# A change to a kernel

A Trainium2 kernel in raw Bass. Each change is traced through the code before it is run; then its result is given, and at the end why.

## The inputs

From the reference program:

~~~python
kernel_name = 'mk_decoder_preln_d2_seqx_r8_99a5a8'
~~~

The reference program's inputs, by name, type and shape:

~~~text
x: float32 [4, 256, 256]
ctx_2048: float32 [4, 256, 256]
itok_BxS_13_99985: int32 [4, 256]
L0_attn_Wqkv: float32 [256, 768]
L0_attn_Wo: float32 [256, 256]
L0_ffn_Wg: float32 [16, 256]
L0_ffn_W1: float32 [16, 176, 256]
L0_ffn_W3: float32 [16, 176, 256]
L0_ffn_W2: float32 [16, 256, 176]
L0_ffn_Ws1: float32 [352, 256]
L0_ffn_Ws3: float32 [352, 256]
L0_ffn_Ws2: float32 [256, 352]
L1_attn_w_qkv: float32 [768, 256]
L1_attn_w_proj: float32 [256, 256]
L1_ffn_w_gate: float32 [1024, 256]
L1_ffn_w_up: float32 [1024, 256]
L1_ffn_w_down: float32 [256, 1024]
L1_ffn_ln_weight: float32 [1024]
~~~

## The kernel

This version passes the check below. Parts that the changes do not touch are left out, as marked.

~~~python
from contextlib import ExitStack
import numpy as np
import concourse.bass as bass
from concourse import mybir
ALU = mybir.AluOpType
ACT = mybir.ActivationFunctionType
AX = mybir.AxisListType
F32 = mybir.dt.float32
F16 = mybir.dt.float16
BF16 = mybir.dt.bfloat16
I32 = mybir.dt.int32
U32 = mybir.dt.uint32
RADD = bass.bass_isa.ReduceOp.add
RMAX = bass.bass_isa.ReduceOp.max
P = 128
B, S, D = 4, 256, 256
T = B * S
KT = D // P
JT = S // P
H, HD = 16, 16
# ... lines 21 to 29 left out
HASH_TILES = E1 * F1 // P
HASH_PAIRS = HASH_TILES // 2
VOCAB = 12500
INNER = 1024
LN_EPS, RMS_EPS = 1e-5, 1e-6
ROUND = 12582912.0
# ... lines 36 to 40 left out
ITS = 2 * B
ALL_MOE = B * MOE_PAIRS
MIXED = {it: (MOE_PAIRS * (it - 2), MOE_PAIRS) for it in range(2, 2 + B)}
# ... lines 44 to 62 left out
W_SLICE = W_COLS // B
LOW_PIECE = 400
TERN = 2048
def max_bank(it, n):
    return 2 if is_mixed(it - 1) else MAX_BANKS[n % 3]
def exp_bank(it, n):
# ... lines 69 to 74 stand in the diff
    return 5 - n % 2 if n < ALL_MOE else gate_bank(n)
C_ID, C_QK, C_KQ, C_COS, C_SIN, C_SELH, C_PAD = 0, P, 2 * P, 3 * P, 3 * P + 32, 3 * P + 64, 3 * P + 80
# ... lines 77 to 102 left out
        self.sem, self.per = sem, per
    def at(self, turn, k):
        return turn * self.per + k
def decoder(nc, x, tok, w0, wg, ctxT, w1, w3, w2, tern, lnw, const, ident16, sel0, out):
    ctx = ExitStack()
    with ctx:
        cursor = [-(-nc.sbuf_base // 32) * 32]
        def sb(name, shape, dt, at=None):
# ... lines 111 to 117 left out
        def sig(name, per=1):
            return Signal(ctx.enter_context(nc.semaphore(name)), per)
        xs = sb("xs", [P, 2 * B, D], F32)
        cst = sb("cst", [P, C_COLS], F32)
        id16 = sb("id16", [P, P], F16)
# ... lines 123 to 126 left out
        half = sb("half", [P, 11], F32)
# ... lines 128 to 131 left out
        wt = sb("wt", [P, 3, TERN], F16, at=wt_at)
# ... lines 133 to 160 left out
        yr = sb("yr", [P, JT, D], F32)
        yTh = sb("yTh", [P, KT, S], F16)
# ... lines 163 to 184 left out
        qh = sb("qh", [P, JT, D], F16)
        qq = sb("qq", [P, JT, D], F16)
# ... lines 187 to 210 left out
        wms = sb("wms", [P, 5], F32)
# ... lines 212 to 215 left out
        scal = sb("scal", [P, 2], F32)
# ... lines 217 to 222 left out
        lnwb = sb("lnwb", [P, INNER], F32, at=w_at)
        fs = sb("fs", [P, 2, INNER], F32, at=w_at + 4096)
        fh = sb("fh", [P, 2, INNER], F32, at=w_at + 12288)
        fw = sb("fw", [P, 2, INNER], F32, at=w_at + 20480)
        fqT = sb("fqT", [P, 2, 8, P], F16, at=w_at + 32768)
        fsq = sb("fsq", [P, 2, INNER], BF16, at=w_at + 36864)
        ssq = sb("ssq", [P, 2], F32, at=w_at + 45056)
        sse = sb("sse", [P, 2], F32, at=w_at + 45088)
        rms = sb("rms", [P, 2], F32, at=w_at + 45120)
        ga = sb("ga", [P, 2], F32, at=w_at + 45152)
        gb = sb("gb", [P, 2], F32, at=w_at + 45184)
        gc = sb("gc", [P, 2], F32, at=w_at + 45216)
        gd = sb("gd", [P, 2], F32, at=w_at + 45248)
        gf = sb("gf", [P, 2], F32, at=w_at + 45312)
        gg = sb("gg", [P, 2, 2, JT], F32, at=w_at + 45344)
        ff = sb("ff", [P, 2, INNER], F32, at=w_at + 47424)
        fyT = sb("fyT", [P, 2, KT, S], F16, at=w_at + 45376)
        cd = sb("cd", [P, E1, KT, D], F32, at=w_at + 55616)
        ps = ctx.enter_context(nc.psum_tensor("ps", [P, 8, 512], F32))
        def bank16(n, dt=F16):
            return ps[:, n, :].bitcast(dt)
        ident = cst[:, C_ID:C_ID + P]
# ... lines 245 to 271 left out
        y_ok = sig("y_ok")
        x_ok = sig("x_ok")
        xm_ok = sig("xm_ok")
        xt_ok = sig("xt_ok")
# ... lines 276 to 281 left out
        v_ok = sig("v_ok", 2)
# ... lines 283 to 300 left out
        q_ok = sig("q_ok")
        hq_ok = sig("hq_ok")
        q_T = sig("q_T")
        q_ev = sig("q_ev")
# ... lines 305 to 315 left out
        t_scale = sig("t_scale")
        tern_q = sig("tern_q")
# ... lines 318 to 323 left out
        e_add = sig("e_add")
        e_dn = sig("e_dn")
        f_gu = sig("f_gu", 2)
        f_sil = sig("f_sil", 2)
        f_h = sig("f_h", 2)
        f_w = sig("f_w", 2)
        f_sq = sig("f_sq")
        f_p = sig("f_p")
        f_q = sig("f_q")
        f_qT = sig("f_qT", 2)
# ... lines 334 to 339 stand in the diff
        xb = xs[:, :, :].rearrange("p (b j) d -> p b j d", b=B)
# ... lines 341 to 348 stand in the diff
            order += [("head", it + 1)] * (it + 1 < B) + [("router", it - 1)] * (1 <= it <= B)
            order += [("output", it) if it < B else ("tail", it - B)]
        f_turn = {key: n for n, key in enumerate(order)}
# ... lines 352 to 358 stand in the diff
            sp.dma_start(xb[:, 0:1], x_v[:, 0:1]).then_inc(d_x.sem, 16)
            sp.dma_start(cst[:, :], const).then_inc(d_c.sem, 16)
            sp.dma_start(w0s[:, 0:KT * QKV], w0[:, 0:KT * QKV]).then_inc(d_wqkv.sem, 16)
            sp.dma_start(id16[:, :], ident16).then_inc(d_c.sem, 16)
            sp.dma_start(xb[:, 1:B], x_v[:, 1:B]).then_inc(d_rest.sem, 16)
            sp.dma_start(w0s[:, KT * QKV:2048], w0[:, KT * QKV:2048]).then_inc(d_w0.sem, 16)
# ... lines 365 to 377 left out
            for n in range(4):
                if n:
                    sp.wait_ge(tern_q.sem, n)
# ... lines 381 to 383 left out
            sp.dma_start(lnwb[:, :], lnw[None, :].to_broadcast([P, INNER])).then_inc(d_lnw.sem, 16)
            with sp.Fori(0, B) as b:
                sp.wait_ge(f_add.sem, 2 * b + 2)
# ... lines 387 to 389 left out
        def _(g):
            def rsqrt_ln(kind, b):
                ln = ln_turn[kind, b]
                g.wait_ge(moments.sem, ln + 1)
                g.tensor_tensor(ve[:, ln % 2, :], mv[:, ln % 2, :, 1], half[:, 8:10], ALU.add).then_inc(veps.sem, 1)
                g.wait_ge(veps.sem, ln + 1)
                g.tensor_tensor(rstd[:, ln % 2, :], ve[:, ln % 2, :], half[:, 0:2], ALU.pow).then_inc(rstd_ok.sem, 1)
            def split_lo(b, n):
                g.wait_ge(wst_hi.sem, wst_hi.at(b, n + 1))
                for a in range(0, W_SLICE, LOW_PIECE):
                    cols = slice(b * W_SLICE + a, b * W_SLICE + a + LOW_PIECE)
# ... lines 401 to 403 left out
            def stepped(ins):
                step[0] += 1
                ins.then_inc(p_step.sem, 1)
                g.wait_ge(p_step.sem, step[0])
            def ternary(n):
# ... lines 409 to 417 left out
                g.tensor_tensor(winv[:, ks], wms[:, ks], half[:, 2:2 + ks.stop - ks.start], ALU.pow).then_inc(t_scale.sem, 1)
                g.wait_ge(t_scale.sem, n + 1)
# ... lines 420 to 423 left out
                stepped(last)
                stepped(g.tensor_scalar(w, w, ROUND + 1.0, ROUND - 1.0, ALU.min, ALU.max))
                if n == 1:
# ... lines 427 to 432 stand in the diff
            g.memset(half[:, 10:11], RMS_EPS)
# ... lines 434 to 447 left out
            g.tensor_scalar(ch[:, :, :, :], cs[:, :, :, :], 1.0, None, ALU.mult).then_inc(c_hi.sem, 1)
# ... lines 449 to 474 left out
            rsqrt_ln("head", 6)
            ternary(2)
            rsqrt_ln("tail", 1)
# ... lines 478 to 499 stand in the diff
                pe.wait_ge(ready, value)
                for kt in range(KT):
                    for j in range(JT):
# ... lines 503 to 513 stand in the diff
                terms = [(lh, rh), (lh, rl), (ll, rh)]
                for n, (a, c) in enumerate(terms):
                    for kt in range(KT):
                        mm = pe.matmul(out_ap, a(kt), c(kt), start=(n == 0 and kt == 0), stop=(n == 2 and kt == KT - 1))
                return mm
            def unit(n):
                first = 8 * (n // 3)
                return ([first + 2 * i for i in range(4)], P) if n % 3 == 0 else \
                       ([first + 4 * (n % 3 - 1) + 2 * i for i in range(2)], S)
            def stack(it, u):
                if u == 0:
                    pe.wait_ge(qk_st.sem, qk_st.at(it, 2))
                    pe.wait_ge(v_ok.sem, v_ok.at(it, 2))
# ... lines 527 to 530 left out
                src = (qst, kst)[u % 2]
# ... lines 532 to 537 left out
            def scores_max(it, n):
# ... lines 539 to 557 left out
                first = max_bank(it, n)
                for par in range(2):
                    bank = ps[:, first + par, :].rearrange("p (h k) -> p h k", k=width)
# ... lines 561 to 640 left out
                    pe.wait_ge(f_lo.sem, f_turn["tail", it - B - 2] + 1)
# ... lines 642 to 725 left out
            def down(n):
                kind, b, p = pair_of(n)
                last = tiles_of(n) - 1
                if kind == "moe":
                    pe.wait_ge(e_hc.sem, n + 1)
                    if p == 0 and b:
                        pe.wait_ge(xm_ok.sem, b)
                    bank, first, final = 1, p == 0, n + 1 == pairs_upto(kind, b)
                else:
                    pe.wait_ge(e_hb.sem, n + 1)
                    if n == ALL_MOE:
                        pe.wait_ge(d_cd.sem, 16)
                    bank, first, final = gate_bank(n), True, True
                for par in range(last + 1):
                    w = w2f[:, (2 * p + par) * D:(2 * p + par + 1) * D] if kind == "moe" else cd[:, p, par, :]
                    for j in range(JT):
                        mm = pe.matmul(ps[:, bank, j * D:(j + 1) * D],
                                       hs[:, n % 4, par * S + j * P:par * S + (j + 1) * P], w,
                                       start=(first and par == 0 and j == 0), stop=(final and par == last),
                                       skip_group_check=True)
                mm.then_inc(e_dn.sem, 1)
            def gates(it, k):
                if k < MIXED.get(it, (0, 0))[1]:
                    gate(MIXED[it][0] + k)
# ... lines 750 to 752 left out
            def outs(it, k):
                first, count = MIXED.get(it, (0, 0))
                if k < count:
# ... lines 756 to 761 stand in the diff
                gates(it, 0)
# ... lines 763 to 768 stand in the diff
                    project(it + 1, 0)
                gates(it, 1)
                if it + 1 >= B:
                    first_turn(it + 1)
                if routes:
# ... lines 774 to 779 stand in the diff
                gates(it, 2)
# ... lines 781 to 785 left out
                outs(it, 2)
                values(it, 1)
# ... lines 788 to 793 stand in the diff
                gates(it, 4)
# ... lines 795 to 803 left out
                if it + 1 < ITS:
# ... lines 805 to 814 stand in the diff
            def phase_b0(it):
                gates(it, 7)
                turn32(o, o_ok.sem, o_ok.at(it, 2))
# ... lines 818 to 820 left out
                pe.wait_ge(f_lo.sem, f_turn["output", it] + 1)
# ... lines 822 to 837 left out
                pe.wait_ge(q_ev.sem, q_turn["context", it] + 1)
# ... lines 839 to 857 left out
                outs(it, 13)
            def phase_b1(it):
                b = it - B
# ... lines 861 to 876 stand in the diff
                gates(it, 9)
# ... lines 878 to 882 left out
                if it + 1 < ITS:
# ... lines 884 to 890 stand in the diff
                outs(it, 11)
                gates(it, 12)
# ... lines 893 to 917 left out
            for it in range(B, ITS):
# ... lines 919 to 975 stand in the diff
            first_cols = KT * QKV
# ... lines 977 to 985 stand in the diff
                if older is not None and older[0] == "moe":
                    act.wait_ge(e_b.sem, pairs_upto(*older))
                elif older is not None:
                    act.wait_ge(e_a.sem, pairs_upto(*older))
                split_hi("router" if kind == "moe" else "tail", b, yah[:, slot_of(kind, b), :, :], bank)
            def stacks(it, j):
# ... lines 992 to 996 left out
                act.activation(vts[it % 2][:, j, :, 0:HD], ps[:, 7, 0:D].rearrange("p (h c) -> p h c", h=H), ACT.Copy,
                               scale=1.0 if it < B else scalh[:, it % 2, j:j + 1]).then_inc(v_ok.sem, 1)
# ... lines 999 to 1002 left out
            def turned_queries(it, u):
# ... lines 1004 to 1006 left out
                act.activation(qTs[it % 2][:, 4 * u:4 * u + 4, :], bank16(6)[:, :].rearrange("p (a t) -> p a t", a=4),
                               ACT.Copy).then_inc(st_a.sem, 1)
# ... lines 1009 to 1013 left out
            def maxima_turned(it):
                act.wait_ge(m_T.sem, m_T.at(it, 1))
                act.activation(mT[:, :], bank16(0, BF16)[:, 0:S], ACT.Copy).then_inc(m_ok.sem, 1)
            def exponentials(it, n):
# ... lines 1018 to 1020 left out
                for par in range(2):
                    dst = pk1[n // 3][:, par, :] if n % 3 == 0 else pk0[:, n % 3 - 1, par, :]
                    act.activation(dst, ps[:, exp_bank(it, n) + par, :], ACT.Exp,
                                   scale=float(HD) ** -0.5).then_inc(p_ok.sem, 1)
# ... lines 1025 to 1032 left out
            def router_turned(b):
                act.wait_ge(cw_T.sem, b + 1)
                act.activation(cT[0:33, b * S:(b + 1) * S], bank16(0)[0:33, 0:S], ACT.Copy).then_inc(cw_ok.sem, 1)
            def slices(b, n):
# ... lines 1037 to 1040 left out
                act.activation(wh[n][:, b * W_SLICE:(b + 1) * W_SLICE], stage[:, n, :], ACT.Copy).then_inc(wst_hi.sem, 1)
            def magnitudes(n):
                act.wait_ge(d_ts.sem, 16 * (n + 1))
                cuts = (0, 768, 1536, 2048) if n == 0 else (0, 1024, 2048)
                for i, (a, z) in enumerate(zip(cuts, cuts[1:])):
                    if n or i:
                        act.wait_ge(abs_ok.sem, i + (2 * n + 1 if n else 0))
                    act.activation(absj[:, 0:z - a], tstage[:, a:z], ACT.Abs,
                                   accum_out=asum[:, i:i + 1]).then_inc(abs_ok.sem, 1)
            def silu_of(n):
# ... lines 1051 to 1053 left out
                w = tiles_of(n) * S
                act.activation(hs[:, n % 4, 0:w], ps[:, gate_bank(n), 0:w], ACT.Silu).then_inc(e_sil.sem, 1)
# ... lines 1056 to 1067 stand in the diff
                if routes:
# ... lines 1069 to 1074 stand in the diff
                if routes:
                    router_exp(it - 1)
                exponentials(it, 3)
                stacks(it + 1, 0)
# ... lines 1079 to 1088 stand in the diff
                if it == 1:
                    slices(3, 0)
# ... lines 1091 to 1093 left out
            def phase_b0(it):
# ... lines 1095 to 1110 left out
                sil(it, 11)
                sil(it, 12)
# ... lines 1113 to 1119 stand in the diff
                    router_turned(it - 1)
                if it + 1 < ITS:
# ... lines 1122 to 1128 stand in the diff
                sil(it, 12)
            act.wait_ge(d_wqkv.sem, 16)
            act.activation(w0h[:, 0:first_cols], w0s[:, 0:first_cols], ACT.Copy).then_inc(w0_hi.sem, 1)
            first_turn(0)
            act.wait_ge(d_w0.sem, 32)
            act.activation(w0h[:, first_cols:], w0s[:, first_cols:], ACT.Copy).then_inc(w0_hi.sem, 1)
# ... lines 1135 to 1142 left out
                phase_a(it)
                phase_b0(it)
# ... lines 1145 to 1185 stand in the diff
        def _(dve):
            start, count = [0], [0]
            def link(ins):
                count[0] += 1
                ins.then_inc(v_step.sem, 1)
                dve.wait_ge(v_step.sem, start[0] + count[0])
            TT, TS = dve.tensor_tensor, dve.tensor_scalar
# ... lines 1193 to 1204 left out
            def moments_of(kind, b):
                ln = ln_turn[kind, b]
                for j in range(JT):
                    last = dve.bn_stats(st[:, ln % 2, j, :], tile_of(b % B, j))
                last.then_inc(stats.sem, 1)
                dve.wait_ge(stats.sem, ln + 1)
                for j in range(JT):
                    last = dve.bn_aggr(mv[:, ln % 2, j, :], st[:, ln % 2, j, :])
                last.then_inc(moments.sem, 1)
            def normalised(kind, b, dst=y, own=True):
                ln = ln_turn[kind, b]
                dve.wait_ge(rstd_ok.sem, ln + 1)
                for j in range(JT):
                    last = TS(dst[:, j, :], tile_of(b % B, j), mv[:, ln % 2, j, 0:1], rstd[:, ln % 2, j:j + 1],
                              ALU.subtract, ALU.mult)
                last.then_inc(y_ok.sem, 1)
                if own:
                    dve.wait_ge(y_ok.sem, ln + 1)
            def tile_of(b, j):
                return xs[:, 2 * b + j, :]
# ... lines 1225 to 1265 left out
            def experts_lo(kind, b, bank):
                s = slot_of(kind, b)
                split_lo("router" if kind == "moe" else "tail", b, yal[:, s, :, :], yah[:, s, :, :], bank)
            def int8(src, scales, dst=qq, ready=q_ok):
                link(dve.tensor_reduce(am[:, 0:2], src[:, :, :], AX.X, ALU.max, apply_absolute_value=True))
                link(TS(sf[:, 0:2], am[:, 0:2], 1e-5, None, ALU.max))
                TS(sd[:, 0:2], sf[:, 0:2], 1.0 / 127.0, None, ALU.mult)
                link(dve.reciprocal(ri[:, 0:2], sf[:, 0:2]))
                link(TS(sc[:, 0:2], ri[:, 0:2], 127.0, None, ALU.mult))
                for worth, w in scales:
                    TS(worth, sd[:, 0:2], wms[:, w:w + 1], None, ALU.mult)
                for j in range(JT):
                    last = TS(qf[:, j, :], src[:, j, :], sc[:, j:j + 1], ROUND, ALU.mult, ALU.add)
                link(last)
                TS(dst[:, :, :], qf[:, :, :], -ROUND, 127.0, ALU.add, ALU.min).then_inc(ready.sem, 1)
# ... lines 1281 to 1392 left out
            def times_up(n):
# ... lines 1394 to 1397 left out
                TT(hs[:, n % 4, 0:w], hs[:, n % 4, 0:w], ps[:, up_bank(n), 0:w], ALU.mult).then_inc(e_hb.sem, 1)
            def times_share(n):
# ... lines 1400 to 1402 left out
                TT(hs[:, n % 4, 0:w], hs[:, n % 4, 0:w], ps[:, gate_bank(n), 0:w], ALU.mult).then_inc(e_hc.sem, 1)
            def own_added(n):
# ... lines 1405 to 1407 left out
                if turn:
                    dve.wait_ge(e_add.sem, turn)
# ... lines 1410 to 1414 left out
                last.then_inc(e_add.sem, 1)
                dve.wait_ge(e_add.sem, turn + 1)
            def hb(it, k):
                if k < MIXED.get(it, (0, 0))[1]:
                    times_up(MIXED[it][0] + k)
            def hc(it, k):
                if MIXED.get(it, (ALL_MOE, 0))[0] < ALL_MOE and k < MIXED[it][1]:
                    times_share(MIXED[it][0] + k)
            def own(it, k):
                first, count = MIXED.get(it, (0, 0))
                if first >= ALL_MOE and 0 < k <= count:
                    own_added(first + k - 1)
            def experts_added(b):
# ... lines 1428 to 1433 stand in the diff
                    first_weights_low(1)
# ... lines 1435 to 1443 left out
                hc(it, 0)
                if it + 1 < B:
# ... lines 1446 to 1451 stand in the diff
                    experts_lo("moe", it - 1, 0)
                hc(it, 1)
                if routes:
                    router_scores(it - 1)
# ... lines 1456 to 1461 stand in the diff
                    context_rounded(1)
                turned(it, 0)
                hc(it, 2)
                if routes:
# ... lines 1466 to 1476 stand in the diff
                low_parts(it + 1, 1)
# ... lines 1478 to 1483 stand in the diff
                    context_rounded(3)
                turned(it, 1)
# ... lines 1486 to 1491 stand in the diff
                hc(it, 6)
                own(it, 6)
                dve.wait_ge(o_ok.sem, o_ok.at(it, 2))
            def ending(it):
# ... lines 1496 to 1500 left out
                own(it, 12)
                if 2 <= it < 2 + B:
# ... lines 1503 to 1508 stand in the diff
                b = it
                split_lo("output", b, yTl[:, :, :], yTh[:, :, :])
# ... lines 1511 to 1514 left out
                TT(xj(b), xj(b), ps[:, 6, :].rearrange("p (j d) -> p j d", j=JT), ALU.add).then_inc(x_ok.sem, 1)
# ... lines 1516 to 1527 left out
                to_e4m3(qq[:, :, :].rearrange("p j d -> p (j d)"), cf[:, :, :].rearrange("p j d -> p (j d)"),
                        rA[:, :], rB[:, :]).then_inc(q_ok.sem, 1)
# ... lines 1530 to 1553 left out
                TT(xj(b), xj(b), rr[:, :, D:2 * D], ALU.add).then_inc(x_ok.sem, 1)
                dve.wait_ge(x_ok.sem, 2 * b + 2)
                hc(it, 10)
                own(it, 10)
                ending(it)
# ... lines 1559 to 1564 stand in the diff
                own(it, 7)
# ... lines 1566 to 1580 stand in the diff
                hb(it, 9)
                maximum(it + 1, 5)
                hc(it, 9)
                own(it, 9)
# ... lines 1585 to 1591 stand in the diff
            moments_of("head", 0)
# ... lines 1593 to 1613 left out
                phase_b0(it)
# ... lines 1615 to 1676 stand in the diff
            added(2 * B - 2)
            added(2 * B - 1)
# ... lines 1679 to 1713 left out
~~~

## The check

Each version is built for the chip and then run in the instruction-level simulator with its race detector on. The run must end, and the outputs must be finite and agree with the reference within bounds. A version can fail by a data race, a semaphore race, a deadlock, NaN or inf, wrong values, a read of memory that it has not written, or a refusal by the build. The simulator fills memory that was never written with NaN and refuses most reads of bytes that still belong to an earlier tile.

## Change 1, to the kernel above

~~~diff
--- before.py
+++ after.py
@@ -69,6 +69,16 @@
     return 2 if is_mixed(it) else 2 + 2 * (n % 2)
 def back_bank(it):
     return 0 if is_mixed(it) else 1
+def out_bank(it):
+    return 2 if it == ITS - 1 else 6
+def turn_bank(it):
+    return 3 if it == ITS - 1 else 7
+def ffn_banks(t, c):
+    return (4, 5) if t >= 4 and c else (6, 7)
+def ffn_turn_bank(t):
+    return 6 if t < 2 else 2
+def ffn_out_bank(t):
+    return 6 if t < 2 else 0
 def gate_bank(n):
     return 4 + n % 2 if n < ALL_MOE else (4, 5, 1)[(n - ALL_MOE) % 3]
 def up_bank(n):
@@ -334,6 +344,9 @@
         f_ev = sig("f_ev", 2)
         f_dn = sig("f_dn")
         f_add = sig("f_add")
+        fr_ok = sig("fr_ok")
+        fr_T = sig("fr_T")
+        fr_ev = sig("fr_ev")
         block = ctx.enter_context(nc.Block())
         x_v = x.rearrange("b (j p) d -> p b j d", p=P)
         out_v = out.rearrange("b (j p) d -> p b j d", p=P)
@@ -341,8 +354,9 @@
         order = [("head", 0), ("head", 1)]
         for it in range(ITS):
             order += [("router", it - 1)] * (1 <= it <= B)
+            order += [("ffn", 0), ("ffn", 1)] * (it == ITS - 1)
             order += [("context", it) if it < B else ("tail", it - B)] + [("head", it + 2)] * (it + 2 < ITS)
-        order += [("ffn", b) for b in range(B)]
+        order += [("ffn", 2), ("ffn", 3)]
         ln_turn = {key: n for n, key in enumerate(order)}
         order = [("head", 0)]
         for it in range(ITS):
@@ -352,7 +366,6 @@
         order = []
         for it in range(ITS):
             order += [("head", it + 1)] * (B <= it + 1 < ITS) + [("context", it) if it < B else ("output", it - B)]
-        order += [("ffn", b) for b in range(B)]
         q_turn = {key: n for n, key in enumerate(order)}
         @block.sync
         def _(sp):
@@ -427,6 +440,17 @@
                     g.wait_ge(lg_ok.sem, B)
                     g.wait_ge(xa_ok.sem, B)
                 g.tensor_scalar(wt0[:, :] if n == 0 else wt[:, n - 1, :], w, -ROUND, 1.0, ALU.add, ALU.mult).then_inc(tern_q.sem, 1)
+            def inner_product(t):
+                j = t % 2
+                if t >= 2:
+                    g.wait_ge(f_q.sem, t - 1)
+                for c in range(2):
+                    g.wait_ge(f_h.sem, f_h.at(t, c + 1))
+                    g.tensor_tensor(fw[:, j, c * 512:(c + 1) * 512], fh[:, j, c * 512:(c + 1) * 512],
+                                    lnwb[:, c * 512:(c + 1) * 512], ALU.mult).then_inc(f_w.sem, 1)
+                g.wait_ge(f_sq.sem, t + 1)
+                stepped(g.tensor_tensor(sse[:, j:j + 1], ssq[:, j:j + 1], half[:, 10:11], ALU.add))
+                g.tensor_tensor(rms[:, j:j + 1], sse[:, j:j + 1], half[:, 0:1], ALU.pow).then_inc(f_p.sem, 1)
             g.memset(half[:, 0:2], -0.5)
             g.memset(half[:, 2:8], -1.0)
             g.memset(half[:, 8:10], LN_EPS)
@@ -478,22 +502,18 @@
             rsqrt_ln("head", 7)
             ternary(3)
             rsqrt_ln("tail", 2)
-            rsqrt_ln("tail", 3)
             rsqrt_ln("ffn", 0)
             g.wait_ge(d_lnw.sem, 16)
-            for t in range(2 * B):
-                b, j = divmod(t, 2)
-                if j == 0 and b < B - 1:
-                    rsqrt_ln("ffn", b + 1)
-                if t >= 2:
-                    g.wait_ge(f_q.sem, t - 1)
-                for c in range(2):
-                    g.wait_ge(f_h.sem, f_h.at(t, c + 1))
-                    g.tensor_tensor(fw[:, j, c * 512:(c + 1) * 512], fh[:, j, c * 512:(c + 1) * 512],
-                                    lnwb[:, c * 512:(c + 1) * 512], ALU.mult).then_inc(f_w.sem, 1)
-                g.wait_ge(f_sq.sem, t + 1)
-                stepped(g.tensor_tensor(sse[:, j:j + 1], ssq[:, j:j + 1], half[:, 10:11], ALU.add))
-                g.tensor_tensor(rms[:, j:j + 1], sse[:, j:j + 1], half[:, 0:1], ALU.pow).then_inc(f_p.sem, 1)
+            inner_product(0)
+            rsqrt_ln("ffn", 1)
+            rsqrt_ln("tail", 3)
+            inner_product(1)
+            rsqrt_ln("ffn", 2)
+            inner_product(2)
+            inner_product(3)
+            rsqrt_ln("ffn", 3)
+            for t in range(4, 2 * B):
+                inner_product(t)
         @block.tensor
         def _(pe):
             def turn32(src, ready, value, bank=7):
@@ -503,11 +523,11 @@
                         mm = pe.transpose(ps[:, bank, kt * S + j * P:kt * S + (j + 1) * P],
                                           src[:, j, kt * P:(kt + 1) * P], ident)
                 mm.then_inc(fT.sem, 1)
-            def turn16(src, ready, value):
+            def turn16(src, ready, value, bank=7):
                 pe.wait_ge(ready.sem, value)
                 for kt in range(KT):
                     for j in range(JT):
-                        mm = pe.transpose(bank16(7)[:, kt * S + j * P:kt * S + (j + 1) * P],
+                        mm = pe.transpose(bank16(bank)[:, kt * S + j * P:kt * S + (j + 1) * P],
                                           src[:, j, kt * P:(kt + 1) * P], id16[:, :])
                 mm.then_inc(q_T.sem, 1)
             def three(out_ap, lh, ll, rh, rl):
@@ -756,6 +776,64 @@
                     spread(first + k)
                 if 0 < k <= count:
                     down(first + k - 1)
+            def gate_up(t, c):
+                b, j = divmod(t, 2)
+                u = 2 * t + c
+                if c == 0:
+                    pe.wait_ge(fr_ev.sem, b + 1)
+                if u == 0:
+                    pe.wait_ge(tern_q.sem, 4)
+                    pe.wait_ge(v_ok.sem, v_ok.at(ITS - 1, 2))
+                if t < 4 or c == 0:
+                    if t < 4:
+                        before = u
+                    else:
+                        before = u - 1 if t > 4 else u
+                    if before:
+                        pe.wait_ge(f_h.sem, before)
+                    if t and c == 0 and t <= 2:
+                        pe.wait_ge(f_add.sem, t)
+                elif t == 4:
+                    pe.wait_ge(e_add.sem, HASH_PAIRS * B)
+                else:
+                    pe.wait_ge(f_h.sem, u - 1)
+                for w in range(2):
+                    for kt in range(KT):
+                        mm = pe.matmul(ps[:, ffn_banks(t, c)[w], :], fyT[:, b % 2, kt, j * P:(j + 1) * P],
+                                       wt[:, w, kt * INNER + c * 512:kt * INNER + (c + 1) * 512],
+                                       start=(kt == 0), stop=(kt == 1))
+                    mm.then_inc(f_gu.sem, 1)
+            def rounded_turned(b):
+                pe.wait_ge(fr_ok.sem, b + 1)
+                first = ffn_turn_bank(2 * b)
+                if b == 1:
+                    pe.wait_ge(xt_ok.sem, B)
+                elif b > 1:
+                    pe.wait_ge(f_ev.sem, f_ev.at(2 * b - 3 + (b == 3), 2))
+                for kt in range(KT):
+                    for j in range(JT):
+                        mm = pe.transpose(bank16(first)[:, kt * S + j * P:kt * S + (j + 1) * P],
+                                          qh[:, j, kt * P:(kt + 1) * P], id16[:, :])
+                mm.then_inc(fr_T.sem, 1)
+            def inner_turned(t):
+                pe.wait_ge(f_q.sem, t + 1)
+                if t:
+                    pe.wait_ge(f_ev.sem, f_ev.at(t - 1, 2))
+                if t >= 2:
+                    pe.wait_ge(fr_ev.sem, t // 2 + (t < 2 * B - 2) + (t % 2 and t < 2 * B - 3))
+                for c in range(8):
+                    mm = pe.transpose(ps[:, ffn_turn_bank(t) + c // 4, (c % 4) * P:(c % 4 + 1) * P],
+                                      ff[:, t % 2, c * P:(c + 1) * P], ident)
+                    if c % 4 == 3:
+                        mm.then_inc(f_qT.sem, 1)
+            def ffn_down(t):
+                if t:
+                    pe.wait_ge(f_add.sem, t)
+                pe.wait_ge(f_ev.sem, f_ev.at(t, 2))
+                for c in range(8):
+                    mm = pe.matmul(ps[:, ffn_out_bank(t), 0:D], fqT[:, t % 2, c, :], wt[:, 2, c * D:(c + 1) * D],
+                                   start=(c == 0), stop=(c == 7))
+                mm.then_inc(f_dn.sem, 1)
             def phase_a(it):
                 routes = 1 <= it <= B
                 scores_exp(it, 0)
@@ -763,6 +841,8 @@
                 if it + 1 < B:
                     first_turn(it + 1)
                 ups(it, 0)
+                if it == ITS - 1:
+                    rounded_turned(0)
                 scores_exp(it, 1)
                 outs(it, 0)
                 if it + 1 < B:
@@ -774,6 +854,8 @@
                     router_norm_turned(it - 1)
                 ups(it, 1)
                 scores_exp(it, 2)
+                if it == ITS - 1:
+                    gate_up(0, 0)
                 outs(it, 1)
                 if it + 1 >= B:
                     project(it + 1, 0)
@@ -788,6 +870,8 @@
                 gates(it, 3)
                 ups(it, 3)
                 back(it, 0)
+                if it == ITS - 1:
+                    gate_up(0, 1)
                 project(it + 1, 1)
                 scores_exp(it, 4)
                 outs(it, 3)
@@ -805,10 +889,14 @@
                     stack(it + 1, 2)
                     stack(it + 1, 3)
                 outs(it, 5)
+                if it == ITS - 1:
+                    inner_turned(0)
                 values(it, 3)
                 scores_max(it + 1, 0)
                 gates(it, 6)
                 back(it, 1)
+                if it == ITS - 1:
+                    ffn_down(0)
                 ups(it, 6)
                 scores_max(it + 1, 1)
                 outs(it, 6)
@@ -861,16 +949,21 @@
                 gates(it, 7)
                 scores_max(it + 1, 2)
                 ups(it, 7)
-                turn16(qq, q_ok, it + 1)
+                turn16(qq, q_ok, it + 1, turn_bank(it))
+                if it == ITS - 1:
+                    gate_up(1, 0)
                 outs(it, 7)
                 scores_max(it + 1, 3)
                 gates(it, 8)
                 pe.wait_ge(q_ev.sem, q_turn["output", b] + 1)
                 for j in range(JT):
                     for kt in range(KT):
-                        mm = pe.matmul(ps[:, 6, j * D:(j + 1) * D], yTh[:, kt, j * P:(j + 1) * P],
+                        mm = pe.matmul(ps[:, out_bank(it), j * D:(j + 1) * D], yTh[:, kt, j * P:(j + 1) * P],
                                        wt0[:, 1536 + kt * D:1536 + (kt + 1) * D], start=(kt == 0), stop=(kt == 1))
                 mm.then_inc(att_ok.sem, 1)
+                if it == ITS - 1:
+                    gate_up(1, 1)
+                    rounded_turned(1)
                 ups(it, 8)
                 scores_max(it + 1, 4)
                 outs(it, 8)
@@ -884,7 +977,7 @@
                     maxima_turned(it + 1)
                 gates(it, 10)
                 ups(it, 10)
-                turn32(yr, y_ok.sem, ln_turn["tail", b] + 1)
+                turn32(yr, y_ok.sem, ln_turn["tail", b] + 1, turn_bank(it))
                 outs(it, 10)
                 gates(it, 11)
                 ups(it, 11)
@@ -919,57 +1012,29 @@
                 phase_a(it)
                 phase_b1(it)
             pe.wait_ge(f_lo.sem, 4 * B)
-            for k in range(HASH_PAIRS):
-                gates(ITS, k)
-                outs(ITS, k)
-            outs(ITS, HASH_PAIRS)
-            def gate_up(t):
-                b, j = divmod(t, 2)
-                pe.wait_ge(q_ev.sem, 3 * B + b + 1)
-                for c in range(2):
-                    u = 2 * t + c
-                    if u >= 2:
-                        pe.wait_ge(f_h.sem, u - 1)
-                    for w in range(2):
-                        for kt in range(KT):
-                            mm = pe.matmul(ps[:, 2 * (u % 2) + w, :], fyT[:, b % 2, kt, j * P:(j + 1) * P],
-                                           wt[:, w, kt * INNER + c * 512:kt * INNER + (c + 1) * 512],
-                                           start=(kt == 0), stop=(kt == 1))
-                        mm.then_inc(f_gu.sem, 1)
-            def rounded_turned(b):
-                pe.wait_ge(q_ok.sem, 2 * B + b + 1)
-                for kt in range(KT):
-                    for j in range(JT):
-                        mm = pe.transpose(bank16(6)[:, kt * S + j * P:kt * S + (j + 1) * P],
-                                          qq[:, j, kt * P:(kt + 1) * P], id16[:, :])
-                mm.then_inc(q_T.sem, 1)
-            def ffn_down(t):
-                b, j = divmod(t, 2)
-                pe.wait_ge(f_q.sem, t + 1)
-                if t:
-                    pe.wait_ge(f_ev.sem, f_ev.at(t - 1, 2))
-                for c in range(8):
-                    mm = pe.transpose(ps[:, 4 + c // 4, (c % 4) * P:(c % 4 + 1) * P], ff[:, j, c * P:(c + 1) * P], ident)
-                    if c % 4 == 3:
-                        mm.then_inc(f_qT.sem, 1)
-                if t:
-                    pe.wait_ge(f_add.sem, t)
-                pe.wait_ge(f_ev.sem, f_ev.at(t, 2))
-                for c in range(8):
-                    mm = pe.matmul(ps[:, 7, 0:D], fqT[:, j, c, :], wt[:, 2, c * D:(c + 1) * D],
-                                   start=(c == 0), stop=(c == 7))
-                mm.then_inc(f_dn.sem, 1)
-            pe.wait_ge(e_add.sem, HASH_PAIRS * B)
-            pe.wait_ge(tern_q.sem, 4)
-            rounded_turned(0)
-            gate_up(0)
-            for t in range(2 * B):
+            gates(ITS, 0)
+            inner_turned(1)
+            gates(ITS, 1)
+            outs(ITS, 1)
+            ffn_down(1)
+            gates(ITS, 2)
+            gate_up(2, 0)
+            outs(ITS, 2)
+            gates(ITS, 3)
+            gate_up(2, 1)
+            outs(ITS, 3)
+            outs(ITS, 4)
+            rounded_turned(2)
+            for t in range(2, 2 * B):
                 if t < 2 * B - 1:
-                    gate_up(t + 1)
-                if t % 2 == 0 and t < 2 * B - 2:
-                    rounded_turned(t // 2 + 1)
-                if t:
+                    gate_up(t + 1, 0)
+                    gate_up(t + 1, 1)
+                if t == 4:
+                    rounded_turned(3)
+                if t > 2:
+                    inner_turned(t - 1)
                     ffn_down(t - 1)
+            inner_turned(2 * B - 1)
             ffn_down(2 * B - 1)
         @block.scalar
         def _(act):
@@ -977,9 +1042,9 @@
             def split_hi(kind, b, dst, bank=7):
                 act.wait_ge(fT.sem, f_turn[kind, b] + 1)
                 act.activation(dst, ps[:, bank, :].rearrange("p (k t) -> p k t", k=KT), ACT.Copy).then_inc(f_hi.sem, 1)
-            def quantised(kind, b):
+            def quantised(kind, b, bank=7):
                 act.wait_ge(q_T.sem, q_turn[kind, b] + 1)
-                act.activation(yTh[:, :, :], bank16(7)[:, 0:KT * S].rearrange("p (k t) -> p k t", k=KT),
+                act.activation(yTh[:, :, :], bank16(bank)[:, 0:KT * S].rearrange("p (k t) -> p k t", k=KT),
                                ACT.Copy).then_inc(q_ev.sem, 1)
             def experts_hi(kind, b, bank):
                 older = last_read_of(kind, b)
@@ -1056,12 +1121,35 @@
             def sil(it, k):
                 if k < MIXED.get(it, (0, 0))[1]:
                     silu_of(MIXED[it][0] + k)
+            def rounded_turned(b):
+                act.wait_ge(fr_T.sem, b + 1)
+                act.activation(fyT[:, b % 2, :, :], bank16(ffn_turn_bank(2 * b))[:, 0:KT * S].rearrange("p (k t) -> p k t", k=KT),
+                               ACT.Copy).then_inc(fr_ev.sem, 1)
+            def silu(t, c):
+                b, j = divmod(t, 2)
+                u = 2 * t + c
+                act.wait_ge(f_gu.sem, f_gu.at(u, 1))
+                act.activation(fs[:, j, c * 512:(c + 1) * 512], ps[:, ffn_banks(t, c)[0], :], ACT.Silu,
+                               scale=gg[:, b % 2, 0, j:j + 1]).then_inc(f_sil.sem, 1)
+            def squares(t):
+                j = t % 2
+                act.wait_ge(f_h.sem, f_h.at(t, 2))
+                act.activation(fsq[:, j, :], fh[:, j, :], ACT.Square, scale=float(INNER) ** -0.5,
+                               accum_out=ssq[:, j:j + 1]).then_inc(f_sq.sem, 1)
+            def down(t):
+                for c in range(2):
+                    act.wait_ge(f_qT.sem, f_qT.at(t, c + 1))
+                    act.activation(fqT[:, t % 2, 4 * c:4 * c + 4, :],
+                                   ps[:, ffn_turn_bank(t) + c, :].rearrange("p (c t) -> p c t", c=4),
+                                   ACT.Copy, bias=-ROUND).then_inc(f_ev.sem, 1)
             def phase_a(it):
                 routes = 1 <= it <= B
                 exponentials(it, 0)
                 sil(it, 0)
                 if it + 1 < B:
                     first_turn(it + 1)
+                if it == ITS - 1:
+                    rounded_turned(0)
                 exponentials(it, 1)
                 if it + 1 >= B:
                     first_turn(it + 1)
@@ -1069,6 +1157,8 @@
                     experts_hi("moe", it - 1, 0)
                 sil(it, 1)
                 exponentials(it, 2)
+                if it == ITS - 1:
+                    silu(0, 0)
                 if it < 2:
                     slices(2 * it, 0)
                 sil(it, 2)
@@ -1079,10 +1169,15 @@
                 if it < 2:
                     slices(2 * it, 1)
                 sil(it, 3)
+                if it == ITS - 1:
+                    silu(0, 1)
                 exponentials(it, 4)
                 sil(it, 4)
                 stacks(it + 1, 1)
                 exponentials(it, 5)
+                if it == ITS - 1:
+                    squares(0)
+                    down(0)
                 turned_queries(it + 1, 0)
                 sil(it, 5)
                 turned_queries(it + 1, 1)
@@ -1113,7 +1208,12 @@
             def phase_b1(it):
                 b = it - B
                 sil(it, 7)
-                quantised("output", b)
+                quantised("output", b, turn_bank(it))
+                if it == ITS - 1:
+                    silu(1, 0)
+                    silu(1, 1)
+                    rounded_turned(1)
+                    squares(1)
                 sil(it, 8)
                 sil(it, 9)
                 if b == 0:
@@ -1122,7 +1222,7 @@
                     maxima_high(it + 1)
                     maxima_turned(it + 1)
                 sil(it, 10)
-                experts_hi("hash", b, 7)
+                experts_hi("hash", b, turn_bank(it))
                 if b < 2:
                     magnitudes(b + 2)
                 sil(it, 11)
@@ -1145,41 +1245,23 @@
             for it in range(B, ITS):
                 phase_a(it)
                 phase_b1(it)
-            for k in range(HASH_PAIRS):
+            sil(ITS, 0)
+            down(1)
+            for k in range(1, HASH_PAIRS):
                 sil(ITS, k)
-            def rounded_turned(b):
-                act.wait_ge(q_T.sem, 3 * B + b + 1)
-                act.activation(fyT[:, b % 2, :, :], bank16(6)[:, 0:KT * S].rearrange("p (k t) -> p k t", k=KT),
-                               ACT.Copy).then_inc(q_ev.sem, 1)
-            def silu(t, c):
-                b, j = divmod(t, 2)
-                u = 2 * t + c
-                act.wait_ge(f_gu.sem, f_gu.at(u, 1))
-                act.activation(fs[:, j, c * 512:(c + 1) * 512], ps[:, 2 * (u % 2), :], ACT.Silu,
-                               scale=gg[:, b % 2, 0, j:j + 1]).then_inc(f_sil.sem, 1)
-            def squares(t):
-                j = t % 2
-                act.wait_ge(f_h.sem, f_h.at(t, 2))
-                act.activation(fsq[:, j, :], fh[:, j, :], ACT.Square, scale=float(INNER) ** -0.5,
-                               accum_out=ssq[:, j:j + 1]).then_inc(f_sq.sem, 1)
-            def down(t):
-                for c in range(2):
-                    act.wait_ge(f_qT.sem, f_qT.at(t, c + 1))
-                    act.activation(fqT[:, t % 2, 4 * c:4 * c + 4, :], ps[:, 4 + c, :].rearrange("p (c t) -> p c t", c=4),
-                                   ACT.Copy, bias=-ROUND).then_inc(f_ev.sem, 1)
-            rounded_turned(0)
-            silu(0, 0)
-            silu(0, 1)
-            for t in range(2 * B):
+                if k > 1:
+                    silu(2, k - 2)
+            rounded_turned(2)
+            for t in range(2, 2 * B):
                 more = t < 2 * B - 1
                 if more:
                     silu(t + 1, 0)
                 squares(t)
                 if more:
                     silu(t + 1, 1)
-                if t % 2 == 0 and t < 2 * B - 2:
-                    rounded_turned(t // 2 + 1)
-                if t:
+                if t == 4:
+                    rounded_turned(3)
+                if t > 2:
                     down(t - 1)
             down(2 * B - 1)
         @block.vector
@@ -1428,6 +1510,41 @@
                 dve.wait_ge(e_dn.sem, pairs_upto("moe", b))
                 TT(xj(b), xj(b), ps[:, 1, :].rearrange("p (j d) -> p j d", j=JT), ALU.add).then_inc(xm_ok.sem, 1)
                 dve.wait_ge(xm_ok.sem, b + 1)
+            def rounded_norm(b):
+                normalised("ffn", b)
+                if b == 0:
+                    dve.wait_ge(t_scale.sem, 4)
+                else:
+                    dve.wait_ge(fr_T.sem, b)
+                int8(y, [(gg[:, b % 2, 0, :], 2), (gg[:, b % 2, 1, :], 3)], qh, fr_ok)
+            def inner(t, c):
+                b, j = divmod(t, 2)
+                u = 2 * t + c
+                dve.wait_ge(f_gu.sem, f_gu.at(u, 2))
+                dve.wait_ge(f_sil.sem, u + 1)
+                cols = slice(c * 512, (c + 1) * 512)
+                dve.scalar_tensor_tensor(fh[:, j, cols], ps[:, ffn_banks(t, c)[1], :], gg[:, b % 2, 1, j:j + 1],
+                                         fs[:, j, cols], ALU.mult, ALU.mult).then_inc(f_h.sem, 1)
+            def largest(t):
+                j = t % 2
+                dve.wait_ge(f_w.sem, f_w.at(t, 2))
+                link(dve.tensor_reduce(ga[:, j:j + 1], fw[:, j, :], AX.X, ALU.max, apply_absolute_value=True))
+            def rounded(t):
+                j = t % 2
+                one = slice(j, j + 1)
+                dve.wait_ge(f_p.sem, t + 1)
+                link(TS(gb[:, one], ga[:, one], rms[:, one], 1e-5, ALU.mult, ALU.max))
+                TS(gf[:, one], gb[:, one], wms[:, 4:5], 1.0 / 127.0, ALU.mult, ALU.mult)
+                link(dve.reciprocal(gc[:, one], gb[:, one]))
+                link(TS(gd[:, one], gc[:, one], 127.0, rms[:, one], ALU.mult, ALU.mult))
+                if t >= 2:
+                    dve.wait_ge(f_qT.sem, f_qT.at(t - 2, 2))
+                TS(ff[:, j, :], fw[:, j, :], gd[:, one], ROUND, ALU.mult, ALU.add).then_inc(f_q.sem, 1)
+            def added(t):
+                b, j = divmod(t, 2)
+                dve.wait_ge(f_dn.sem, t + 1)
+                dve.scalar_tensor_tensor(tile_of(b, j), ps[:, ffn_out_bank(t), 0:D], gf[:, j:j + 1], tile_of(b, j),
+                                         ALU.mult, ALU.add).then_inc(f_add.sem, 1)
             def phase_a(it):
                 routes = 1 <= it <= B
                 if it == 0:
@@ -1446,6 +1563,8 @@
                     queries_keys(it + 1, 0)
                 if it == 0:
                     context_scaled()
+                if it == ITS - 1:
+                    rounded_norm(0)
                 own(it, 0)
                 hb(it, 1)
                 if routes:
@@ -1456,6 +1575,8 @@
                 if it + 1 >= B:
                     queries_keys(it + 1, 0)
                 own(it, 1)
+                if it == ITS - 1:
+                    inner(0, 0)
                 hb(it, 2)
                 if it == 0:
                     context_rounded(0)
@@ -1466,11 +1587,16 @@
                     router_groups(it - 1)
                 own(it, 2)
                 normal(it, 0)
+                if it == ITS - 1:
+                    moments_of("ffn", 1)
                 hb(it, 3)
                 queries_keys(it + 1, 1)
                 hc(it, 3)
                 low_parts(it + 1, 0)
                 own(it, 3)
+                if it == ITS - 1:
+                    inner(0, 1)
+                    largest(0)
                 hb(it, 4)
                 if it == 0:
                     context_rounded(2)
@@ -1478,6 +1604,8 @@
                 hc(it, 4)
                 turned_keys(it + 1, 0)
                 own(it, 4)
+                if it == ITS - 1:
+                    rounded(0)
                 hb(it, 5)
                 turned_keys(it + 1, 1)
                 if it == 0:
@@ -1486,6 +1614,8 @@
                 hc(it, 5)
                 maximum(it + 1, 0)
                 normal(it, 1)
+                if it == ITS - 1:
+                    added(0)
                 own(it, 5)
                 hb(it, 6)
                 maximum(it + 1, 1)
@@ -1503,6 +1633,8 @@
                     experts_added(it - 2)
                 if 2 <= it < ITS - 2:
                     moments_of("head", it + 2)
+                if it == ITS - 2:
+                    moments_of("ffn", 0)
             xj = lambda b: xs[:, 2 * b:2 * b + 2, :]
             blocks = lambda t: t[:, :, :, :].rearrange("p e k (n c) -> p (e k n) c", n=2)
             def phase_b0(it):
@@ -1559,6 +1691,8 @@
             def phase_b1(it):
                 b = it - B
                 int8(o, [(scal[:, :], 1)])
+                if it == ITS - 1:
+                    rounded_norm(1)
                 hb(it, 7)
                 maximum(it + 1, 2)
                 hc(it, 7)
@@ -1566,15 +1700,19 @@
                 maximum(it + 1, 3)
                 dve.wait_ge(att_ok.sem, it + 1)
                 for j in range(JT):
-                    last = dve.scalar_tensor_tensor(tile_of(b, j), ps[:, 6, j * D:(j + 1) * D], scal[:, j:j + 1],
+                    last = dve.scalar_tensor_tensor(tile_of(b, j), ps[:, out_bank(it), j * D:(j + 1) * D], scal[:, j:j + 1],
                                                     tile_of(b, j), ALU.mult, ALU.add)
                 last.then_inc(xt_ok.sem, 1)
+                if it == ITS - 1:
+                    inner(1, 0)
                 hb(it, 8)
                 dve.wait_ge(xt_ok.sem, b + 1)
                 moments_of("tail", b)
                 maximum(it + 1, 4)
                 hc(it, 8)
                 normalised("tail", b, yr, False)
+                if it == ITS - 1:
+                    inner(1, 1)
                 own(it, 8)
                 if b == 0:
                     router_experts(it - 1)
@@ -1585,7 +1723,7 @@
                 maxima_low(it + 1)
                 hb(it, 10)
                 hc(it, 10)
-                experts_lo("hash", b, 7)
+                experts_lo("hash", b, turn_bank(it))
                 own(it, 10)
                 ending(it)
             dve.wait_ge(d_x.sem, 16)
@@ -1615,62 +1753,31 @@
             for it in range(B, ITS):
                 phase_a(it)
                 phase_b1(it)
-            def rounded_norm(b):
-                normalised("ffn", b)
-                int8(y, [(gg[:, b % 2, 0, :], 2), (gg[:, b % 2, 1, :], 3)])
-            def ffn_norm(b):
-                moments_of("ffn", b)
-                rounded_norm(b)
-            dve.wait_ge(t_scale.sem, 4)
-            for k in range(HASH_PAIRS):
-                hb(ITS, k)
-                if k == 0:
-                    ffn_norm(0)
-                hc(ITS, k)
-                own(ITS, k)
+            hb(ITS, 0)
+            largest(1)
+            rounded(1)
+            moments_of("ffn", 2)
+            hb(ITS, 1)
+            added(1)
+            own(ITS, 1)
+            rounded_norm(2)
+            hb(ITS, 2)
+            inner(2, 0)
+            own(ITS, 2)
+            hb(ITS, 3)
+            inner(2, 1)
+            own(ITS, 3)
             own(ITS, HASH_PAIRS)
-            def inner(t):
-                b, j = divmod(t, 2)
-                for c in range(2):
-                    u = 2 * t + c
-                    dve.wait_ge(f_gu.sem, f_gu.at(u, 2))
-                    dve.wait_ge(f_sil.sem, u + 1)
-                    cols = slice(c * 512, (c + 1) * 512)
-                    dve.scalar_tensor_tensor(fh[:, j, cols], ps[:, 2 * (u % 2) + 1, :], gg[:, b % 2, 1, j:j + 1],
-                                             fs[:, j, cols], ALU.mult, ALU.mult).then_inc(f_h.sem, 1)
-            def largest(t):
-                j = t % 2
-                dve.wait_ge(f_w.sem, f_w.at(t, 2))
-                link(dve.tensor_reduce(ga[:, j:j + 1], fw[:, j, :], AX.X, ALU.max, apply_absolute_value=True))
-            def rounded(t):
-                j = t % 2
-                one = slice(j, j + 1)
-                dve.wait_ge(f_p.sem, t + 1)
-                link(TS(gb[:, one], ga[:, one], rms[:, one], 1e-5, ALU.mult, ALU.max))
-                TS(gf[:, one], gb[:, one], wms[:, 4:5], 1.0 / 127.0, ALU.mult, ALU.mult)
-                link(dve.reciprocal(gc[:, one], gb[:, one]))
-                link(TS(gd[:, one], gc[:, one], 127.0, rms[:, one], ALU.mult, ALU.mult))
-                if t >= 2:
-                    dve.wait_ge(f_qT.sem, f_qT.at(t - 2, 2))
-                TS(ff[:, j, :], fw[:, j, :], gd[:, one], ROUND, ALU.mult, ALU.add).then_inc(f_q.sem, 1)
-            def added(t):
-                b, j = divmod(t, 2)
-                dve.wait_ge(f_dn.sem, t + 1)
-                dve.scalar_tensor_tensor(tile_of(b, j), ps[:, 7, 0:D], gf[:, j:j + 1], tile_of(b, j),
-                                         ALU.mult, ALU.add).then_inc(f_add.sem, 1)
-            for t in range(2 * B):
-                b, j = divmod(t, 2)
-                more = j == 0 and b < B - 1
-                if more:
-                    moments_of("ffn", b + 1)
-                inner(t)
-                if t:
-                    largest(t - 1)
-                if more:
-                    rounded_norm(b + 1)
-                if t:
-                    rounded(t - 1)
-                if t >= 2:
+            for t in range(3, 2 * B):
+                if t == 4:
+                    moments_of("ffn", 3)
+                inner(t, 0)
+                inner(t, 1)
+                largest(t - 1)
+                if t == 4:
+                    rounded_norm(3)
+                rounded(t - 1)
+                if t > 3:
                     added(t - 2)
             largest(2 * B - 1)
             rounded(2 * B - 1)
~~~

### Trace

1. Hunks in order.
   - Bank helpers: at `it == 7`, output and turn banks become 2 and 3. FFN gate/up banks are (6,7), or (4,5) for t>=4 with c=1. FFN turn bank is 6 (t<2), else 2. FFN down bank is 6, else 0.
   - Semaphores: `fr_ok`, `fr_T`, `fr_ev` added. `ln_turn` moves ffn 0 and 1 before tail 3. `q_turn` loses ffn.
   - Pool: `inner_product(t)`, interleaved with `rsqrt_ln`.
   - PE: `turn16` takes a bank. `gate_up`, `rounded_turned`, `ffn_down` are redefined, and `inner_turned` is added. FFN work enters phase_a/b1 at it=7, and the tail loop is rewritten.
   - ACT and DVE: the matching helpers move, are placed in it=7, and get new tails. `qh` now holds the rounded FFN input.

2. LN turns. With tail 2 at n: ffn 0 is n+1, ffn 1 is n+2, tail 3 is n+3, ffn 2 is n+4, ffn 3 is n+5.
   - DVE takes moments ffn 0 in `ending(6)`, ffn 1 in phase_a(7), tail 3 in phase_b1(7), then ffn 2, then ffn 3 at t=4: the same order.
   - Pool's `rsqrt_ln` calls run tail 2, ffn 0, ffn 1, tail 3, ffn 2, ffn 3, also in order.
   - The `normalised` calls run ffn 0, ffn 1, tail 3, ffn 2, ffn 3, so the `y_ok` counts match.
   - Whether b=1's hash adds are finished before moments ffn 1 depends on `MIXED` lines that are left out.

3. First FFN tile, t=0, banks 6 and 7.
   - PE `rounded_turned(0)` waits `fr_ok >= 1` and writes bank 6. ACT waits `fr_T >= 1`, copies to `fyT[0]`, and raises `fr_ev`.
   - `gate_up(0,0)` waits `fr_ev >= 1`, `tern_q >= 4` and V's last `v_ok`, so the bank 6 copy is over.
   - `gate_up(0,1)` waits `f_h >= 1`. DVE raises that only after its own bank 7 read and after `f_sil >= 1`, which covers ACT's bank 6 read.
   - `inner_turned(0)` waits `f_q >= 1`, `ffn_down(0)` waits `f_ev >= 2`. `gate_up(1,0)` waits `f_add >= 1`, which closes the question whether bank 6 is still being read by `added(0)`.

4. Banks 2 and 3 in phase_b1(7).
   - `turn16` into bank 3 waits `q_ok >= 8`, which follows `o`, hence the last exponentials.
   - The output matmul uses bank 2. `rounded_turned(1)` writes bank 2 and waits `xt_ok >= 4`, after DVE has read it.
   - `turn32` into bank 3 comes after the `q_ev` wait, so ACT has finished `quantised`.

5. `qh` and `gg` reuse. `rounded_norm(b)` waits `fr_T >= b` before rewriting `qh`, so the previous transposes have completed. `gg[:, 0]` is rewritten for b=2 after `inner(1,1)`, whose wait `f_sil >= 4` covers the ACT reads. `fyT[0]` is rewritten by ACT after `fr_T >= 3`. The Trainium skill's TensorE page says matmuls complete in program order, so `gate_up(1,1)` has ended by then.

6. Tail, hash pairs. The removed loop ran `gates(ITS,k); outs(ITS,k)` for k=0..3, then `outs(ITS,4)`. The new list is `gates(ITS,0)`, `inner_turned(1)`, `gates(ITS,1)`, `outs(ITS,1)`, and so on. `outs(ITS,0)` is gone.
   - Its body is `if k < count: spread(first + k)`, so the last batch's first pair gets no `spread`.
   - Does `hb(ITS,0)` need it? For hash, `up_bank` returns `gate_bank(n)`, and no `ups(ITS, k)` exists, so `spread` looks like the writer of the factor that `times_up` reads. `spread` and the waits of `times_up` are left out, so this stays a strong suspicion.
   - If `times_up` waits for it, DVE stands at `hb(ITS,0)` before `rounded(1)`, while PE stands in `inner_turned(1)` at `f_q >= 2`.

7. Tail, t=2 and t=3 on PE.
   - `gate_up(2,0)`: `before = 4`, `f_h >= 4`, `f_add >= 2`, `fr_ev >= 2`. `added(1)` is placed before DVE's `inner(2,0)`, so these are satisfiable.
   - `rounded_turned(2)` waits `f_ev.at(2*2-3, 2) = f_ev.at(1,2) = 4`. `down(0)` and `down(1)` give 4, so it closes.
   - Loop t=2: `gate_up(3,0)` and `gate_up(3,1)` wait `f_h` 6 and 7. No inner turn is issued, since `t > 2` is false.
   - Loop t=3: `gate_up(4,0)` waits `f_h >= 8` and `fr_ev >= 3`. `gate_up(4,1)` waits `e_add >= 16`. `inner_turned(2)` needs `f_q >= 3`, `f_ev >= 4`, `fr_ev >= 2`. Is `fr_ev >= 2` too low for bank 2, last written by `rounded_turned(2)`? The earlier `fr_ev >= 3` on the same queue covers it. `ffn_down(2)` then waits `f_ev >= 6`.

8. Loop t=4 on PE: `gate_up(5,0)`, `gate_up(5,1)`, then `rounded_turned(3)`, and only afterwards `inner_turned(3)` and `ffn_down(3)`.
   - For b=3, `rounded_turned` runs `pe.wait_ge(f_ev.sem, f_ev.at(2 * b - 3 + (b == 3), 2))`. The turn is 6-3+1 = 4. `f_ev` has per=2, so the value is 4*2+2 = 10.
   - Who raises `f_ev`? Only ACT's `down(t)`, by one for each of c=0,1. Ten requires `down(0)` to `down(4)`.
   - `down(3)` waits `f_qT.at(3,1) = 7`. That increment comes from `inner_turned(3)`, issued on PE after this wait. `down(4)` needs `inner_turned(4)`, in loop t=5.
   - At the wait `f_ev` can reach at most 6 (t=0,1,2). PE never passes it.

9. Can other engines still break the stall in step 8? At t=4 ACT does `silu(5,0)`, `squares(4)`, `silu(5,1)`, then `rounded_turned(3)` waiting `fr_T >= 4`, which PE has not issued. DVE passes `rounded_norm(3)` and `rounded(3)`. In `added(2)` it can finish, since `ffn_down(2)` was issued. At t=5 its `inner(5,0)` and `inner(5,1)` have their matmuls, and it later stops at `f_qT.at(3,2) = 8` or at `f_dn`. None of these raises `f_ev`. The cycle is closed from printed lines alone.

10. Weighing. The bank handovers in steps 3 to 5 close. The missing `outs(ITS,0)` probably stalls PE and DVE even earlier. Independently, `rounded_turned(3)` waits for `f_ev >= 10` when at most 6 can exist, on every schedule. The forecast is that the kernel hangs in the FFN tail, either at the missing spread or at this wait.

Verdict before the run: it deadlocks (chance of passing: 2 in 100).

### Result

The version deadlocked.

~~~text
DeadlockException: Deadlock detected!
simulate(): machine quiescent with 28 timeline(s) still parked — deadlock:
  core 0 I-4936: parked on SemWait { wait: SyncWait { sync_type: semaphore, id: 190, ant_name: Some("f_ev"), wait_mode: sem_ge_imm, wait_value: Some(10), wait_reg: None }, receive_overhead_ns: 29 }
  core 0 I-501: parked on SemWait { wait: SyncWait { sync_type: semaphore, id: 186, ant_name: Some("f_sq"), wait_mode: sem_ge_imm, wait_value: Some(6), wait_reg: None }, receive_overhead_ns: 35 }
  core 0 I-5771: parked on SemWait { wait: SyncWait { sync_type: semaphore, id: 194, ant_name: Some("fr_T"), wait_mode: sem_ge_imm, wait_value: Some(4), wait_reg: None }, receive_overhead_ns: 8 }
[cut]
~~~

## Trying a fix

Step 8's circular wait stops PE at `f_ev` 10; ACT waits at `fr_T` 4, Pool at `f_sq` 6. Bank 2 needs only `down(2)`, hence 6. The same miscount leaves `inner_turned(3)` waiting for `fr_ev` 3, although ACT's fourth copy still reads bank 2; it needs 4.

~~~diff
--- before.py
+++ after.py
@@ -810,5 +810,5 @@
                     pe.wait_ge(xt_ok.sem, B)
                 elif b > 1:
-                    pe.wait_ge(f_ev.sem, f_ev.at(2 * b - 3 + (b == 3), 2))
+                    pe.wait_ge(f_ev.sem, f_ev.at(2 * b - 3 - (b == 3), 2))
                 for kt in range(KT):
                     for j in range(JT):
@@ -821,5 +821,5 @@
                     pe.wait_ge(f_ev.sem, f_ev.at(t - 1, 2))
                 if t >= 2:
-                    pe.wait_ge(fr_ev.sem, t // 2 + (t < 2 * B - 2) + (t % 2 and t < 2 * B - 3))
+                    pe.wait_ge(fr_ev.sem, 3 + (t > 2))
                 for c in range(8):
                     mm = pe.transpose(ps[:, ffn_turn_bank(t) + c // 4, (c % 4) * P:(c % 4 + 1) * P],
~~~

For `b == 3` the wait becomes 6, which `ffn_down(2)` has already required. For `inner_turned(3)`, `fr_ev` 4 follows ACT's copy, whose transposes, `silu(5, 1)` and `squares(4)` need nothing issued later on PE, so no new cycle forms. Reaching this stop required `e_add` 16, which weakens step 6's suspicion of a stall. Wrong values from the absent `outs(ITS, 0)` or a hazard later in the tail remain possible. Chance of passing: 86 in 100.

The patched version passed the check.

The passing run confirms that 6 is reachable and that the kernel ends with values in bounds; the patched version was not run on a chip. The patch cures the stall and adds no needless order: for tiles 2 and 4 to 7 the raised `fr_ev` wait was already met through `gate_up`, and tile 3 needs it. The two faults are not the same miscount, as the try has it: they stand in two expressions, and the `f_ev` turn is two too high while the `fr_ev` count is one too low. No run tested the second hunk alone. That wait could also stand in the loop, after `rounded_turned(3)`.

## Why change 1 failed

A wait must be reachable from increments that do not stand behind it. The rule comes from the code: PE takes its queue in order, and only ACT's `down(t)` raises `f_ev`. A second rule comes from the sharing of a bank: a write must wait for the latest copy out of it. Before the change the rounded input was turned in bank 6 and the inner tiles in banks 4 and 5, so neither had to wait for the other's copy. A chip would hang too; the Trainium skill's page on debugging hangs lists unsatisfiable semaphore waits as a cause.

The trace in hindsight. The forecast was right. Step 8 decided it, and its 10, 6 and 7 recount correctly.

Step 10's "probably stalls PE and DVE even earlier" is false: PE got past those calls to the wait for 10, and the patched version passes while it also omits `outs(ITS,0)`. Step 6 rested there on the left-out `spread` and `times_up`, and the results settle that doubt.

Step 9 left open whether DVE stops at `f_qT.at(3,2) = 8` or at `f_dn`. It is the second: `rounded(4)` waits for `f_qT.at(2,2)` = 6, which is met, and DVE then stops in `added(3)` at `f_dn >= 4`.

Step 7 tested the `fr_ev` wait for tile 2 only and missed tile 3, where 3 is too low. Step 2 left the hash adds open on unprinted lines.

To carry over. When pipelined stages are reordered on an in-order queue, evaluate each computed wait value for every trip and count which increments depend on instructions issued before that wait. Where two producers share a PSUM bank, also check that each later write waits for the latest copy out of it.
